# A change to a kernel

A Trainium2 kernel in Tile. Each change is traced through the code before it is run; then its result is given, and at the end why.

## The inputs

The reference program's inputs, by name, type and shape:

~~~text
x: float32 [6250, 256]
src: int32 [200000]
dst: int32 [200000]
L0_gnn_W: float32 [256, 256]
L0_gnn_b: float32 [256]
L0_mix_Wqkv: float32 [768, 256]
L0_mix_ln1_g: float32 [256]
L0_mix_ln1_b: float32 [256]
L0_mix_W1: float32 [256, 256]
L0_mix_b1: float32 [256]
L0_mix_W2: float32 [256, 256]
L0_mix_b2: float32 [256]
L0_mix_ln2_g: float32 [256]
L0_mix_ln2_b: float32 [256]
L0_ffn_gate_w: float32 [256, 8]
L0_ffn_gate_b: float32 [8]
L0_ffn_w1: float32 [8, 256, 1024]
L0_ffn_b1: float32 [8, 1024]
L0_ffn_w2: float32 [8, 1024, 256]
L0_ffn_b2: float32 [8, 256]
~~~

## The kernel

This version passes the check below. Parts that the changes do not touch are left out, as marked.

~~~python
from contextlib import ExitStack
import concourse.bass as bass
import concourse.tile as tile
from concourse import mybir
from concourse._compat import with_exitstack
F32 = mybir.dt.float32
BF16 = mybir.dt.bfloat16
I32 = mybir.dt.int32
U8 = mybir.dt.uint8
FR = mybir.dt.float32r
AF = mybir.ActivationFunctionType
OP = mybir.AluOpType
AX = mybir.AxisListType
PSUM = bass.MemoryType.PSUM
DRAM = bass.MemoryType.DRAM
P = 128
N_NODES = 6250
N_EDGES = 200000
D = 256
NB = 49
TAIL = N_NODES - (NB - 1) * P
# ... lines 22 to 27 left out
SN, ST = 112, 7
# ... lines 29 to 32 left out
GTS = [t for t in range(2, NB - 1) if t % 2 and t % PER < PER - 1]
DTS = [t for t in range(NB) if t not in GTS]
ND = len(DTS)
# ... lines 36 to 38 left out
NG = 44
NL = P - 2 * NG
HID = NB * GN // 2
HW = NB * GN + NB * GN % 2
# ... lines 43 to 46 left out
GB = 9
LAG = 7
AHEAD = 4
SLOTS_A_ROUND = 14
S_RATE = 1.0104
S_LATE = 6
G_EARLY = 8
XIN = 20
FIRST = 1.1
TAILC = 22
ROW = 2 * D + 2
N_EXP = 8
DFF = 1024
# ... lines 60 to 65 stand in the diff
@with_exitstack
def graph_block_kernel(
    ctx: ExitStack,
    tc: tile.TileContext,
    x, src, dst, gnn_w, gnn_b, wqkv_t, ln1_g, ln1_b, w1_t, b1_c, w2_t, b2, ln2_g, ln2_b,
    gate_w, gate_b, fw1, fb1_c, fw2, fb2, out,
):
    nc = tc.nc
    V = nc.vector
    def rows(t):
        return P if t < NB - 1 else TAIL
    def node_rows(ap, t0, n):
        r = rows(t0)
        return ap[t0 * P:t0 * P + n * r, :].rearrange("(t p) d -> p t d", p=r)
    fours = [(t, 4) for t in range(0, NB - 1, 4)] + [(NB - 1, 1)]
    twos = [(t, 2) for t in range(0, NB - 1, 2)] + [(NB - 1, 1)]
    const = ctx.enter_context(tc.tile_pool(name="const", bufs=1))
    keep = ctx.enter_context(tc.tile_pool(name="keep", bufs=1))
    dram = ctx.enter_context(tc.tile_pool(name="dram", bufs=1, space=DRAM))
    def iota(pool, shape, name, pattern, base=0, mult=0, dtype=F32):
        o = pool.tile(shape, dtype, name=name)
        nc.gpsimd.iota(o, pattern=pattern, base=base, channel_multiplier=mult,
                       allow_small_or_imprecise_dtypes=True)
        return o
    g_dram = dram.tile([N_NODES, 2 * D], F32, name="g_dram")
    agg = dram.tile([AGR, D], F32, name="agg")
    deg_dram = dram.tile([AGR, 1], F32, name="deg_dram")
    idx_dram = dram.tile([P, NGC * P], I32, name="idx_dram")
# ... lines 94 to 105 stand in the diff
        if k not in tabs:
            where = (3, 4, 5, 0, 1, 2, 6)[k]
            tabs[k] = big.tile([P, min(8, NB - 8 * k), 2 * D], FR, name="tab", tag=f"T{where}")
            if k == NB // 8:
                V.tensor_copy(tabs[k][:, 0, :].rearrange("p (h d) -> p h d", h=2),
                              zeros.unsqueeze(1).to_broadcast([P, 2, D]))
        return tabs[k], t - 8 * k
    def rows_of(t0, n):
        o, at = table(t0)
        return o[:rows(t0), at:at + n, :]
    def source(t):
# ... lines 117 to 125 stand in the diff
    rwx = ExitStack()
    rw = rwx.enter_context(tc.tile_pool(name="raww", bufs=2, side="right"))
    rps = early.enter_context(tc.tile_pool(name="rawps", bufs=1, space=PSUM))
    kps = early.enter_context(tc.tile_pool(name="kvps", bufs=1, space=PSUM))
    LE = LR * SE
    dl = raw.tile([LP, LE], I32, name="dl")
    for k, (p0, p1) in enumerate(((0, 32), (32, 64), (64, 96), (96, 112), (112, 120), (120, 124), (124, LP))):
        eng = nc.scalar if k % 2 else nc.sync
        eng.dma_start(dl[p0:p1], dst[p0 * LE:p1 * LE].rearrange("(p e) -> p e", e=LE))
    V.memset(x_last, 0.0)
    def load_w(ap, o, name, pool=wpool):
# ... lines 137 to 139 left out
    def x_in(t0, n):
        r = rows(t0)
        return x_last[:r] if t0 == NB - 1 else xs_in[t0 // 16][:r, t0 % 16:t0 % 16 + n, :]
    def load_x(t0, n, eng=nc.sync):
        eng.dma_start(x_in(t0, n), node_rows(x, t0, n))
# ... lines 145 to 152 left out
    nx = raw.tile([LP, 1], I32, name="nx")
# ... lines 154 to 156 left out
    jp = iota(raw, [P, P], "jp", [[1, P]], mult=-1, dtype=I32)
    identr = const.tile([P, P], FR, name="ident")
    ident = identr.bitcast(F32)
    V.tensor_scalar(identr, jp, 0.0, None, op0=OP.is_equal)
    upto = const.tile([P, P], F32, name="upto")
    V.tensor_scalar(upto, jp, 0.0, None, op0=OP.is_ge)
    ones = const.tile([P, P], F32, name="ones")
    V.memset(ones, 1.0)
    pid = iota(const, [P, NB], "pid", [[P, NB]], mult=1)
    valid = const.tile([P, NB], F32, name="valid")
    V.tensor_scalar(valid, pid, float(N_NODES) - 0.5, None, op0=OP.is_lt)
    iota8 = iota(const, [P, N_EXP], "iota8", [[1, N_EXP]])
    iota8p = const.tile([P, N_EXP], F32, name="iota8p")
    V.tensor_scalar(iota8p, iota8, float(N_EXP), None, op0=OP.add)
    rowb = iota(const, [P, P], "rowb", [[1, P]], dtype=BF16)
    hib = iota(const, [P, HW], "hib", [[1, HW]], base=-HID, dtype=BF16)
    nz = SLOTS // P
    blank = raw.tile([P, nz, 2], F32, name="blank")
    V.memset(blank[:, :, 0:1], 0.0)
    V.memset(blank[:, :, 1:2].bitcast(I32), int(FAR))
    zeros = raw.tile([P, D], F32, name="zeros")
    V.memset(zeros, 0.0)
    mv = raw.tile([P, NB, 2], F32, name="mv")
    rstd = keep.tile([P, NB], F32, name="rstd")
    nmr = keep.tile([P, NB], F32, name="nmr")
# ... lines 182 to 187 stand in the diff
    def rsqrt(pool, o, v, add, name, bufs=1):
        r, w = v.shape
        def t(k):
            return pool.tile([P, w], F32, name=f"rs_{k}{name}", tag=f"rs_{k}{name}", bufs=bufs)[:r]
        h, s, y = t("h"), t("s"), t("y")
        V.tensor_scalar(h, v, add, -0.5, op0=OP.add, op1=OP.mult)
        V.tensor_scalar(y.bitcast(I32), h.bitcast(I32), -0.5, float(0x5F3759DF - 2 ** 22 - 2 ** 30),
                        op0=OP.mult, op1=OP.add)
# ... lines 196 to 199 left out
    def rsqrt_by(pool, o, v, add, name):
# ... lines 201 to 203 left out
        V.tensor_scalar(y.bitcast(I32), h.bitcast(I32), -0.5, float(0x5F3759DF - 2 ** 22 - 2 ** 30),
# ... lines 205 to 211 left out
    def bank():
        return mps.tile([P, 512], F32, name="mm", tag="mm")
    def pair(tag, bufs, name):
        return mx.tile([P, 2, D], F32, name=name, tag=tag, bufs=bufs)
    def wide_pair():
        return mx.tile([P, 2, D + 1], F32, name="s", tag="S", bufs=2)
    def turn(s, r, n):
        tp = bank().rearrange("p (c m) -> p c m", c=2)
        for c in range(2):
            for i in range(n):
                nc.tensor.transpose(tp[:, c, i * r:(i + 1) * r], s[:r, i, c * P:(c + 1) * P], ident[:r, :r])
        return tp
# ... lines 224 to 228 left out
    p16i = iota(raw, [P, 1], "p16i", [[0, 1]], mult=1, dtype=I32)
    V.tensor_scalar(p16i, p16i, 15, None, op0=OP.bitwise_and)
    p16 = raw.tile([P, 1], F32, name="p16")
    V.tensor_scalar(p16, p16i, float(LN), None, op0=OP.mult)
    picks = iota(raw, [P, P + LN - 1], "picks", [[1, P + LN - 1]], base=1 - LN)
    V.tensor_scalar(picks, picks, p16, 0.0, op0=OP.subtract, op1=OP.is_equal)
    grp = iota(raw, [P, ST], "grp", [[-16, ST]], mult=1)
    grp2 = raw.tile([P, ST], F32, name="grp2")
    V.tensor_scalar(grp2, grp, 0.0, None, op0=OP.is_ge)
    V.scalar_tensor_tensor(grp, grp, 15.5, grp2, op0=OP.is_lt, op1=OP.mult)
    nxt = raw.tile([P, P], F32, name="nxt")
    V.tensor_scalar(nxt, jp, -1.0, None, op0=OP.is_equal)
    wrap = raw.tile([P, P], F32, name="wrap")
    V.tensor_scalar(wrap, jp, float(P - 1), None, op0=OP.is_equal)
    sel0 = raw.tile([P, P], F32, name="sel0")
    V.tensor_scalar(sel0, ones, pid[:, 0:1], None, op0=OP.mult)
    V.tensor_scalar(sel0, sel0, 0.0, None, op0=OP.is_equal)
    past = iota(raw, [P, NGC, NGB], "past", [[P, NGC], [-EB, NGB]], mult=1)
    V.tensor_scalar(past, past, 0.0, None, op0=OP.is_ge)
# ... lines 248 to 253 left out
    V.tensor_scalar(goff, goff, float(EB), float(P), op0=OP.add, op1=OP.mult)
# ... lines 255 to 259 left out
    V.tensor_tensor(gone, past, onward.unsqueeze(1).to_broadcast([P, NGC, NGB]), op=OP.mult)
# ... lines 261 to 268 left out
    def dense_of(o, v):
# ... lines 270 to 273 left out
        some = o[:, 6:ND - 1].rearrange("p (k s) -> p k s", s=h + 1)
# ... lines 275 to 303 left out
    V.tensor_scalar(size, size, float(GN), None, op0=OP.add)
# ... lines 305 to 309 left out
    V.tensor_scalar(hm2, hmask, 0.0, None, op0=OP.is_ge)
    V.scalar_tensor_tensor(hmask, hmask, 31.0, hm2, op0=OP.is_le, op1=OP.mult)
# ... lines 312 to 321 left out
        nc.sync.dma_start(w, bass.AP(tensor=ap.tensor, offset=ap.offset, ap=[[0, P], [1, n]]))
# ... lines 323 to 356 left out
        for t0, t1 in ((0, 4), (4, 8), *((t, min(NB, t + 8)) for t in range(8, NB, 8))):
# ... lines 358 to 393 left out
    def all_of(g):
        for _ in g:
            pass
    found = {}
    idxs = []
    def sources(c):
        if c < NGC:
            idxs.append(lists.tile([P, P], I32, name="idxc", tag="idxc", bufs=2))
            nc.sync.dma_start(idxs[c], idx_dram[:, c * P:(c + 1) * P])
    def search():
        lastf = raw.tile([LP, LR], F32, name="lastf")
        V.tensor_copy(lastf, dl[:, SE - 1::SE])
        cuts = (0, 4, ST)
# ... lines 407 to 415 left out
        before = big.tile([P, 16, D], F32, name="before", tag="T5")[0:1, :ST, :SN]
        for h, copy in enumerate((V.tensor_copy, nc.scalar.copy)):
# ... lines 418 to 428 left out
        def window(k):
            er = rw.tile([SN, SW], I32, name="er", tag="er", bufs=4)
            nc.gpsimd.indirect_dma_start(
                out=er, out_offset=None, in_=one_by_one[0],
                in_offset=bass.IndirectOffsetOnAxis(ap=at0i[:, k:k + 1], axis=0))
# ... lines 434 to 454 left out
        full = found["full"] = raw.tile([SN, ST], F32, name="full")
        V.tensor_scalar(full, at0, float(N_EDGES - SW) - 0.5, None, op0=OP.is_lt)
        V.scalar_tensor_tensor(full, cnt[:, LN - 1, :], float(SW) - 0.5, full, op0=OP.is_ge, op1=OP.mult)
        V.tensor_tensor(cnt, cnt, at0.unsqueeze(1).to_broadcast([SN, LN, ST]), op=OP.add)
# ... lines 459 to 474 left out
        after = found["after"] = raw.tile([P, NB], F32, name="after")
# ... lines 476 to 485 left out
    def edge_lists():
# ... lines 487 to 528 left out
        V.tensor_tensor(past, past, fd.unsqueeze(1).to_broadcast([P, NGC, NGB]), op=OP.mult)
# ... lines 530 to 538 left out
        def fetch(tiles, r, at):
            for w, a in zip(tiles, one_by_one):
                nc.gpsimd.indirect_dma_start(out=w[:r], out_offset=None, in_=a,
                                             in_offset=bass.IndirectOffsetOnAxis(ap=at, axis=0))
# ... lines 543 to 554 left out
        live = True
        for _ in range(5):
# ... lines 557 to 614 left out
    def leftovers(first, gend):
# ... lines 616 to 651 left out
        for w, a in zip((dstl, srcl), one_by_one):
            nc.gpsimd.indirect_dma_start(out=w, out_offset=None, in_=a,
                                         in_offset=bass.IndirectOffsetOnAxis(ap=edge, axis=0))
# ... lines 655 to 672 left out
        V.tensor_reduce(odd[:SN, 2:3], found["full"], AX.X, OP.add)
# ... lines 674 to 699 left out
        slots = xbuf[t * P:t * P + n * r, :].rearrange("(t p) d -> p t d", p=r)
# ... lines 701 to 703 left out
    def first_passes():
        NGR = len(twos)
        xts, xnts = {}, {}
        late = []
# ... lines 708 to 712 left out
        def normed(gi):
# ... lines 714 to 717 left out
            for i in range(n):
                v = xts[gi][:r, i, :] if gi in xts else x_in(t0 + i, 1)[:, 0, :]
                nc.scalar.activation(xn[:r, i, :D], v, AF.Identity,
                                     bias=nmr[:r, t0 + i:t0 + i + 1], scale=rstd[:r, t0 + i:t0 + i + 1])
            return xn
        def turned(gi, xn):
            t0, n = twos[gi]
            tp = turn(xn, rows(t0), n)
# ... lines 726 to 733 left out
        for gi in range(NGR):
            t0, n = twos[gi]
            r = rows(t0)
            nn = n * r
# ... lines 738 to 790 left out
    with tc.manual_schedule():
# ... lines 792 to 795 left out
        live = [True, True]
# ... lines 797 to 826 left out
        tp = bank()
# ... lines 828 to 840 left out
    with tc.If(flag == 1):
        with tc.tile_pool(name="gp", bufs=1, side="right") as gp:
# ... lines 843 to 868 left out
            def merged(i):
# ... lines 870 to 879 left out
                rep = gp.tile([P, 1], F32, name="rep", tag="rep")
# ... lines 881 to 889 left out
            for c in range(NC):
                turned(c)
                with tc.For_i(0, P, 1) as i:
# ... lines 893 to 895 left out
                    nc.gpsimd.indirect_dma_start(
                        out=deg_dram, out_offset=bass.IndirectOffsetOnAxis(ap=toi, axis=0),
                        in_=ct, in_offset=None, compute_op=OP.add)
            dg2 = gp.tile([P, AGR // P], F32, name="dg2")
            nc.sync.dma_start(dg2, deg_dram.rearrange("(t p) o -> p (t o)", p=P))
            rsqrt(gp, dinv, dg2[:, :NB], 1.0, "g")
            for t0, n in twos:
                r = rows(t0)
                xs = pair("X", 4, "xt")[:r, :n, :]
                nc.sync.dma_start(xs, node_rows(x, t0, n))
# ... lines 906 to 908 left out
                tp = turn(xs, r, n)
                xt = pair("B", 2, "xtg")
                V.tensor_copy(xt[:, :, :n * r], tp[:, :, :n * r])
                for i in range(n):
                    hp = bank()[:r, :D]
                    for h in range(2):
                        nc.tensor.matmul(hp, xt[:, h, i * r:(i + 1) * r], wqkv_s[:, h, 2 * D:],
                                         start=(h == 0), stop=(h == 1))
                    V.tensor_scalar(xs[:, i, :], hp, dinv[:r, t0 + i:t0 + i + 1], None, op0=OP.mult)
                nc.sync.dma_start(node_rows(agg, t0, n), xs)
                all_of(in_parts(t0, n, xs))
                store_rows(t0, n)
            for c in range(NC):
                turned(c)
                with tc.For_i(0, P, 1) as i:
                    eq, toi = merged(i)
                    gi = gp.tile([P, 1], I32, name="gi", tag="gi")
                    V.tensor_copy(gi, sc[:, bass.ds(i, 1)])
                    g3 = gp.tile([P, 2 * D], FR, name="g3", tag="g3")
                    nc.gpsimd.indirect_dma_start(
                        out=g3, out_offset=None, in_=g_dram,
                        in_offset=bass.IndirectOffsetOnAxis(ap=gi, axis=0))
# ... lines 931 to 937 left out
                    nc.gpsimd.indirect_dma_start(
                        out=agg, out_offset=bass.IndirectOffsetOnAxis(ap=toi, axis=0),
                        in_=sm, in_offset=None, compute_op=OP.add)
            for t0, n in twos:
                xs = pair("X", 4, "xt")[:rows(t0), :n, :]
                nc.sync.dma_start(xs, node_rows(agg, t0, n))
                all_of(in_parts(t0, n, xs))
            V.memset(rel, -1.0)
# ... lines 946 to 958 stand in the diff
        def put_sum(t, ps):
            gi, r = t // 2, rows(t)
            if gi not in sums:
                sums[gi] = pair("G", 3, "ag")
            nc.scalar.activation(sums[gi][:r, t % 2, :], ps[:r, :D], AF.Copy, scale=dinv[:r, t:t + 1])
        def put_rest(t, ps):
            r = rows(t)
# ... lines 966 to 968 left out
        def onehots(lists, p):
            o = []
            for h, (name, row, w) in enumerate((("lo", rowb, P), ("hi", hib, HW))):
                one = de.tile([P, 4, w], BF16, name=name, tag=name, bufs=3)
                V.tensor_tensor(one.rearrange("p g (w t) -> p g w t", t=2),
                                row.rearrange("p (w t) -> p w t", t=2).unsqueeze(1).to_broadcast([P, 4, w // 2, 2]),
                                lists[:, h, 4 * p:4 * p + 4, :].unsqueeze(2).to_broadcast([P, 4, w // 2, 2]),
                                op=OP.is_equal)
                o.append(one)
            return o
        def twice(u):
            c, b = divmod(u, TPC)
            two = de.tile([P, 2, NG, 2], BF16, name="two", tag="two")
            nc.scalar.copy(two, hl[:, c, :, b * NG:(b + 1) * NG].unsqueeze(3).to_broadcast([P, 2, NG, 2]))
            return two
        left = ga.tile([P, 2 * D], FR, name="left", tag="left", bufs=1)
        nc.gpsimd.indirect_dma_start(out=left, out_offset=None, in_=g_dram,
                                     in_offset=bass.IndirectOffsetOnAxis(ap=srcl, axis=0))
        def dense():
            mats, made, parts = {}, [], {}
            acc_ps = ohl = None
            half = NG // 4
            def share(p):
                return (p - 1) * NB // (half - 1), p * NB // (half - 1)
            def widened(u, p):
                s0, s1 = share(p)
                o = parts[p] = de.tile([P, 5, P], FR, name="A_r", tag="A_r")
                nc.scalar.copy(o[:, :s1 - s0, :], mats[u][:, s0:s1, :])
            two = twice(0)
            made.append((0, 0, onehots(two, 0)))
            def counted():
                if made and made[0][:2] < (u, p):
                    uu, pp, (lo, hi) = made.pop(0)
                    for i in range(2):
                        g = 4 * pp + 2 * i
                        bp = bps.tile([P, 512], F32, name="bp", tag="bp")
                        both = bp[:, :2 * NB * GN].rearrange("p (s k) -> p s k", k=2 * GN)
                        for h in range(2):
                            nc.tensor.matmul(both[:, :, h * GN:(h + 1) * GN], lo[:, 2 * i + h, :],
                                             hi[:, 2 * i + h, :NB * GN].rearrange("p (s k) -> p s k", k=GN),
                                             start=True, stop=True)
                        if g < NL:
                            nc.scalar.copy(mats[uu][:, :, GN * g:GN * (g + 2)], both)
# ... lines 1012 to 1029 left out
                            mats[u] = de.tile([P, NB, P], U8, name="A", tag="A")
# ... lines 1031 to 1050 left out
        def gather():
            tiles, ohs = {}, {}
            ps = rest = None
            for j in range(NGT + LAG):
                if j < NGT:
                    gt = tiles[j] = ga.tile([P, 2 * D], FR, name="gt", tag="gt")
                    nc.gpsimd.indirect_dma_start(
                        out=gt, out_offset=None, in_=g_dram,
                        in_offset=bass.IndirectOffsetOnAxis(ap=idxs[j // P][:, j % P:j % P + 1], axis=0))
# ... lines 1060 to 1088 left out
        def small(shape, name, bufs=2, dtype=F32):
            return rd.tile(shape, dtype, name=name, tag=name, bufs=bufs)
        def routing(batch, lgt, slots):
            tiles = [(gi, i) for gi in batch for i in range(twos[gi][1])]
# ... lines 1093 to 1153 left out
            for b, (gi, i) in enumerate(tiles):
                r = rows(twos[gi][0])
                ins = nc.gpsimd.indirect_dma_start(
# ... lines 1157 to 1161 left out
        def rounds():
            NGR = len(twos)
            xts, qs, ss, slots = {}, {}, {}, {}
# ... lines 1165 to 1173 left out
            def of(gi):
                t0, n = twos[gi]
                return t0, n, rows(t0)
# ... lines 1177 to 1188 left out
            def norm(o, s, r, i, at, rs, nb):
                nc.scalar.activation(o[:r, i, :], s[:r, i, :], AF.Identity, bias=nb[:r, at:at + 1],
                                     scale=rs[:r, at:at + 1])
            def add_bias(c):
# ... lines 1193 to 1195 left out
            def to_slot(c):
                t0, n, r = of(c)
                slot = slots[c] = rd.tile([P, 2, ROW], F32, name="slot", tag="slot", bufs=3)
# ... lines 1199 to 1211 left out
            def slot_turn(c):
                t0, n, r = of(c)
                tps[c] = turn(slots[c][:, :, :D], r, n)
            def slot_turned(c):
# ... lines 1216 to 1218 left out
            def gate(c):
# ... lines 1220 to 1230 left out
            scale = []
# ... lines 1232 to 1238 left out
            def scaled(a):
                t0, n, r = of(a)
                s = ss[a] = wide_pair()[:, :, :D]
                for i in range(n):
                    nc.scalar.activation(s[:r, i, :], xts[a][:r, i, :], AF.Identity,
                                         bias=nmr[:r, t0 + i:t0 + i + 1], scale=rstd[:r, t0 + i:t0 + i + 1])
# ... lines 1245 to 1266 left out
            def mix_norm(a, at, tiles):
# ... lines 1268 to 1274 left out
            def mix_turned(a):
                t0, n, r = of(a)
                tp = tps.pop("a")
                x1t = x1ts[a] = pair("B", 2, "x1t")
                for h in range(2):
                    nc.scalar.activation(x1t[:, h, :n * r], tp[:, h, :n * r], AF.Identity, bias=be1_c[:, h:h + 1],
                                         scale=g1_c[:, h:h + 1])
            def first(a):
                t0, n, r = of(a)
                hp = hps[a] = bank().rearrange("p (c m) -> p c m", c=2)
# ... lines 1285 to 1288 left out
            def gelu(a):
                t0, n, r = of(a)
                hp = hps.pop(a)
# ... lines 1292 to 1294 left out
            def second(a):
# ... lines 1296 to 1298 left out
                yp = yps[a] = bank().rearrange("p (c m) -> p c m", c=2)
# ... lines 1300 to 1310 left out
            def gain(b):
                t0, n, r = of(b)
                V.tensor_mul(ss[b][:r, :n, :], ss[b][:r, :n, :], ln2_g_s[:r].unsqueeze(1).to_broadcast([r, n, D]))
            def shift(b):
                t0, n, r = of(b)
                V.tensor_add(xts[b][:r, :n, :], xts[b][:r, :n, :], ln2_b_s[:r].unsqueeze(1).to_broadcast([r, n, D]))
            def joined(b):
# ... lines 1318 to 1324 left out
            def start_roots():
                scale.append(roots())
                next(scale[-1])
            def end_roots():
                walk(scale[-1])
            batches = {}
            S_ = SLOTS_A_ROUND
            takes = {c: c + 3 for c in range(TAILC - 1)}
            takes[TAILC - 1] = TAILC + 2
            for a in range(NGR):
# ... lines 1335 to 1342 left out
                at(k + 10, mix_norm, a, 0, (0, 1))
# ... lines 1344 to 1354 left out
                at(k + 11, mix_norm, a, 2, (0, 1))
                at(k + 11, shift, a)
                at(k + 13, gain, a)
                at(k + 14, joined, a)
            for c, r in takes.items():
                k = S_ * r
                needs[k - 2] = c
                at(k - 2, add_bias, c)
# ... lines 1363 to 1365 left out
                at(k + 13, slot_turn, c)
                at(k + 14, slot_turned, c)
                at(k + 15, gate, c)
                if c % 2 == 0:
                    b = batches[c] = [None, None]
                def put_logits(c=c):
                    b = batches[c - c % 2]
                    if b[0] is None:
                        b[0] = small([P, 5, N_EXP], "lgt")
                    logits(c, b[0], 2 * (c % 2))
                at(k + 16, put_logits)
                if c % 2:
                    def begin(c=c):
                        b = batches[c - 1]
# ... lines 1380 to 1386 stand in the diff
                at(S_ * r + 8, start_roots)
                at(S_ * r + 9, end_roots)
            def to_sum(c, first):
# ... lines 1390 to 1407 stand in the diff
                nc.scalar.copy(slot[:r, :n, D:2 * D], xt[:r, :n, :])
            def all_roots():
                all_of(roots())
            tail = {}
            def tail_lists(c):
                tail[c] = small([P, 5, N_EXP], "lgt")
                if c == NGR - 1:
                    V.memset(tail[c], 0.0)
            def tail_logits(c, k, i):
                logits(c, tail[k], i)
            def tail_routing(k, cs):
                tail[k, 0] = routing(cs, tail[k], slots)
            def go(k, times):
                for _ in range(times):
                    walk(tail[k, 0])
            z = S_ * (NGR - 1)
            b0, b1, b2 = TAILC, TAILC + 1, NGR - 1
# ... lines 1425 to 1446 stand in the diff
                while c is not None and any(twos[c][0] + i not in there for i in range(twos[c][1])):
                    yield "wait"
                for f, args in sorted(plan.get(k, []), key=lambda e: e[0] is scaled):
                    f(*args)
                yield
            for b in batches.values():
                all_of(b[1])
        G, Dn, S = gather(), dense(), rounds()
        n_dense = (ND + 1) * (NG // 4)
        ahead = NG // 4
        counts = {"g": 0, "d": 0, "s": 0}
        alive = {"g": G, "d": Dn, "s": S}
        def step(name):
            if name in alive:
                got = next(alive[name], "end")
                if got == "wait":
                    print("WAIT", n, counts)
                if got == "end":
                    del alive[name]
                elif got != "wait":
                    counts[name] += 1
# ... lines 1468 to 1579 stand in the diff
    import numpy as _np
    import concourse.bacc as _bacc
    import concourse.tile as _tile
    from concourse.bass_utils import run_bass_kernel_spmd as _run
    def given(name):
        return _np.asarray(inputs[name])
    arrays = {
# ... lines 1587 to 1591 left out
        "w2_t": given("L0_mix_W2").T, "b2": given("L0_mix_b2"),
        "ln2_g": given("L0_mix_ln2_g"), "ln2_b": given("L0_mix_ln2_b"),
        "gate_w": given("L0_ffn_gate_w"), "gate_b": given("L0_ffn_gate_b"),
        "fw1": given("L0_ffn_w1"), "fb1_c": given("L0_ffn_b1").reshape(64, 128).T,
        "fw2": given("L0_ffn_w2"), "fb2": given("L0_ffn_b2"),
# ... lines 1597 to 1599 left out
    for name in _INS:
        a = _np.ascontiguousarray(arrays[name])
        sent[f"in_{name}"] = a
        args.append(nc.dram_tensor(f"in_{name}", a.shape, mybir.dt.from_np(a.dtype), kind="ExternalInput").ap())
    args.append(nc.dram_tensor("out_0", (N_NODES, D), F32, kind="ExternalOutput").ap())
# ... lines 1605 to 1608 left out
~~~

## The check

Each version is built for the chip and then run in the instruction-level simulator with its race detector on. The run must end, and the outputs must be finite and agree with the reference within bounds. A version can fail by a data race, a semaphore race, a deadlock, NaN or inf, wrong values, a read of memory that it has not written, or a refusal by the build. The simulator fills memory that was never written with NaN and refuses most reads of bytes that still belong to an earlier tile. Tile gives a tile its slot at its first write; tiles of one tag take their slots in the order in which the code first writes them, while other ready work may be reordered; a deadlock over slots is found when the kernel is built.

## Change 1, to the kernel above

~~~diff
--- before.py
+++ after.py
@@ -60,6 +60,7 @@
 CAP = 977
 SLOTS = N_EXP * CAP
 NCT = (CAP + P - 1) // P
+EARLY = 3
 EPS = 1e-5
 MOST = 250
 FAR = 1.0e6
@@ -94,12 +95,16 @@
     q_dram = dram.tile([len(twos), P, 2, 2 * P], F32, name="q_dram")
     xbuf = dram.tile([SLOTS, ROW], F32, name="xbuf")
     main = ExitStack()
-    lists = main.enter_context(tc.tile_pool(name="lists", bufs=1))
+    wpool = main.enter_context(tc.tile_pool(name="wts", bufs=1))
+    mx = main.enter_context(tc.tile_pool(name="mx", bufs=1))
+    mps = main.enter_context(tc.tile_pool(name="mmps", bufs=3, space=PSUM))
+    tables = ExitStack()
+    big = tables.enter_context(tc.tile_pool(name="big", bufs=1))
+    lists = tables.enter_context(tc.tile_pool(name="lists", bufs=1))
     rel = lists.tile([P, NGC * P], BF16, name="rel")
     hl = lists.tile([P, NDC, 2, TPC * NG], BF16, name="hl")
     dsub = lists.tile([P, NB], F32, name="dsub")
     srcl = lists.tile([P, 1], I32, name="srcl")
-    big = main.enter_context(tc.tile_pool(name="big", bufs=1))
     tabs = {}
     def table(t):
         k = t // 8
@@ -117,9 +122,6 @@
         o, at = table(t)
         return o[:, at, :]
     xs_in = [big.tile([P, 16, D], F32, name="x_in", tag=f"T{k}") for k in range(3)]
-    wpool = main.enter_context(tc.tile_pool(name="wts", bufs=1))
-    mx = main.enter_context(tc.tile_pool(name="mx", bufs=1))
-    mps = main.enter_context(tc.tile_pool(name="mmps", bufs=3, space=PSUM))
     early = ExitStack()
     raw = early.enter_context(tc.tile_pool(name="raw", bufs=1, side="right"))
     x_last = raw.tile([P, 1, D], F32, name="x_last")
@@ -182,6 +184,7 @@
     dinv = keep.tile([P, NB], F32, name="dinv")
     kvb = keep.tile([P, 2, 132], F32, name="kvb")
     base = keep.tile([P, N_EXP], F32, name="base")
+    few = keep.tile([P, 1], F32, name="few")
     V.memset(base, 0.0)
     mstat = keep.tile([P, 6, 2], F32, name="mstat")
     V.memset(mstat, 1.0)
@@ -946,13 +949,13 @@
             V.memset(hl, 400.0)
             V.memset(dsub, -FAR)
     early.close()
-    with tc.tile_pool(name="ga", bufs=GB, side="right") as ga, \
-            tc.tile_pool(name="de", bufs=2, side="right") as de, \
-            tc.tile_pool(name="gaps", bufs=2, space=PSUM) as gps, \
-            tc.tile_pool(name="deps", bufs=1, space=PSUM) as dps, \
-            tc.tile_pool(name="bups", bufs=2, space=PSUM) as bps, \
-            tc.tile_pool(name="rounds", bufs=2, side="right") as rd, \
-            tc.manual_schedule():
+    rd = main.enter_context(tc.tile_pool(name="rounds", bufs=2, side="right"))
+    ga = tables.enter_context(tc.tile_pool(name="ga", bufs=GB, side="right"))
+    de = tables.enter_context(tc.tile_pool(name="de", bufs=2, side="right"))
+    gps = tables.enter_context(tc.tile_pool(name="gaps", bufs=2, space=PSUM))
+    dps = tables.enter_context(tc.tile_pool(name="deps", bufs=1, space=PSUM))
+    bps = tables.enter_context(tc.tile_pool(name="bups", bufs=2, space=PSUM))
+    with tc.manual_schedule():
         sums = {}
         there = set()
         scatters = []
@@ -1380,7 +1383,7 @@
                         b[1] = routing([c - 1, c], b[0], slots)
                         walk(b[1])
                     at(k + 17, begin)
-                    soon = (18, 19, 19, 20, 21, 21, 22, 22, 23, 23)
+                    soon = (18, 19, 19, 20, 21, 21, 25, 25, 26, 26)
                     for d in soon if c == TAILC - 1 else (18, 24, 25, 26, 27, 28, 29, 29, 31, 32):
                         at(k + d, lambda c=c: walk(batches[c - 1][1]))
             for r in range(NGR):
@@ -1390,18 +1393,24 @@
                 t0, n, r = of(c)
                 xt = xts[c][:r, :n, :]
                 V.scalar_tensor_tensor(xt, sums.pop(c)[:r, :n, :], 0.0, xt, op0=OP.max, op1=OP.add)
-                nc.sync.dma_start(node_rows(out, t0, n), xt)
                 for i in range(n):
                     stat(xts[c][:r, i, :], r, first + i)
+            def stored(c):
+                t0, n, r = of(c)
+                nc.sync.dma_start(node_rows(out, t0, n), xts[c][:r, :n, :])
+            def lead(times=1):
+                for _ in range(times):
+                    next(begun[0], None)
+            def enough():
+                V.tensor_scalar(few, base[:, 0:1], float(EARLY * P) - 0.5, None, op0=OP.is_lt)
             def filled(c, first):
                 t0, n, r = of(c)
                 if c == TAILC:
                     slot = rd.tile([P, 2, ROW], F32, name="slot", tag="slot", bufs=3)
                 else:
-                    slot = de.tile([P, NB, P], U8, name="A", tag="A").rearrange("p s d -> p (s d)").bitcast(F32)
-                    slot = slot[:, :2 * ROW].rearrange("p (t d) -> p t d", t=2)
+                    slot = begun[1].tile([P, 2, ROW], F32, name="slot", tag="slot")
                 slots[c] = slot
-                xt = xts.pop(c)
+                xt = xts[c]
                 for i in range(n):
                     norm(slot[:, :, :D], xt, r, i, first + i, *scale)
                 V.tensor_copy(slot[:, :n, 2 * D + 1].bitcast(I32), pid[:, t0:t0 + n])
@@ -1425,22 +1434,25 @@
             last = b2
             needs[z + 18], needs[z + 19], needs[z + 27] = b0, b1, b2
             for k, f, *args in (
+                    (16, enough),
                     (18, add_bias, b0), (18, to_sum, b0, 0),
                     (19, mix_stats, last, 2), (19, add_bias, b1),
                     (20, to_sum, b1, 4),
                     (21, start_roots), (22, end_roots),
-                    (23, mix_norm, last, 2, (0, 1)), (24, filled, b0, 0),
-                    (24, gain, last), (24, shift, last), (25, joined, last),
-                    (25, slot_turn, b0), (25, filled, b1, 4), (26, slot_turned, b0),
-                    (26, slot_turn, b1), (26, tail_lists, b0),
-                    (27, gate, b0), (27, add_bias, b2), (27, to_sum, b2, 0), (27, slot_turned, b1),
+                    (23, mix_norm, last, 2, (0, 1)),
+                    (24, gain, last), (24, shift, last), (24, joined, last),
+                    (25, lead), (25, filled, b0, 0), (25, stored, b0), (25, stored, b1),
+                    (26, lead, 2), (26, slot_turn, b0), (26, filled, b1, 4),
+                    (27, slot_turned, b0), (27, lead), (27, slot_turn, b1), (27, tail_lists, b0),
+                    (28, slot_turned, b1), (28, gate, b0), (28, add_bias, b2), (28, to_sum, b2, 0), (28, stored, b2),
                     (28, gate, b1), (28, all_roots),
                     (28, tail_logits, b0, b0, 0), (28, tail_logits, b1, b0, 2),
                     (28, tail_routing, b0, [b0, b1]), (28, go, b0, 2),
-                    (29, filled, b2, 0), (29, slot_turn, b2), (29, slot_turned, b2), (29, gate, b2),
+                    (29, lead, 1), (29, filled, b2, 0), (29, slot_turn, b2), (29, slot_turned, b2),
+                    (29, lead, 1), (29, gate, b2),
                     (29, tail_lists, b2), (29, go, b0, 3), (29, tail_logits, b2, b2, 0),
-                    (29, tail_routing, b2, [b2]), (29, go, b2, 2), (29, go, b0, 6),
-                    (30, go, b2, 2), (30, go, b2, 20)):
+                    (29, lead, 2), (29, tail_routing, b2, [b2]), (29, go, b2, 2), (29, go, b0, 6),
+                    (30, go, b2, 2), (30, lead, 2), (30, go, b2, 1), (30, lead, 3), (30, go, b2, 20), (30, lead, 30)):
                 at(z + k, f, *args)
             for k in range(max(plan) + 1):
                 c = needs.get(k)
@@ -1468,112 +1480,185 @@
                     return True
             return False
         g_rate = (NGT + LAG - 0.8 * ahead) / (n_dense - G_EARLY - ahead)
+        s_end = SLOTS_A_ROUND * (len(twos) - 1) + 25
+        begun = []
         for n in range(n_dense + 1):
             step("d")
-            while counts["s"] < (n - S_LATE) * S_RATE and step("s"):
+            while counts["s"] < min(s_end, (n - S_LATE) * S_RATE) and step("s"):
                 pass
             while counts["g"] < 0.8 * min(n + 1, ahead) + max(0, n + 1 - ahead) * g_rate and step("g"):
                 pass
         print("MAIN", counts, alive.keys())
+        while counts["s"] < s_end:
+            step("s")
+        assert "g" not in alive and "d" not in alive
+    tables.close()
+    slots2 = main.enter_context(tc.tile_pool(name="slots2", bufs=2, side="right"))
+    fw = main.enter_context(tc.tile_pool(name="fw", bufs=2))
+    fa = main.enter_context(tc.tile_pool(name="fa", bufs=2))
+    fc = main.enter_context(tc.tile_pool(name="fc", bufs=1))
+    fps = main.enter_context(tc.tile_pool(name="fps", bufs=2, space=PSUM))
+    fb1_s = fc.tile([P, N_EXP * 8], F32, name="fb1_s")
+    fb2_s = fc.tile([P, N_EXP, D], F32, name="fb2_s")
+    last = CAP - (NCT - 1) * P
+    FF = DFF // P
+    def size_of(i):
+        return P if i < NCT - 1 else last
+    def slots_at(e):
+        xe = fa.tile([P, NCT, ROW], F32, name="xe", tag="xe")
+        who = fa.tile([P, NCT], I32, name="who", tag="who")
+        return xe, who
+    def load_in(e):
+        w1e = fa.tile([P, 2, DFF], F32, name="w1e", tag="w1e")
+        nc.sync.dma_start(w1e, fw1[e].rearrange("(c p) f -> p c f", p=P))
+        return w1e
+    def load_out(e):
+        w2e = fa.tile([P, FF, D], F32, name="w2e", tag="w2e")
+        nc.sync.dma_start(w2e, fw2[e].rearrange("(c p) d -> p c d", p=P))
+        return w2e
+    def load_slots(e, xe, i0, i1):
+        r0 = e * CAP
+        full = min(i1, NCT - 1)
+        if full > i0:
+            nc.sync.dma_start(xe[:, i0:full, :],
+                              xbuf[r0 + i0 * P:r0 + full * P, :].rearrange("(t p) d -> p t d", p=P))
+        if i1 == NCT:
+            nc.sync.dma_start(xe[:last, NCT - 1, :], xbuf[r0 + (NCT - 1) * P:r0 + CAP, :])
+    def owners(xe, who, i0, i1):
+        for a0, a1, r in ((i0, min(i1, NCT - 1), P), (NCT - 1, i1, last)):
+            if a1 > a0:
+                V.tensor_copy(who[:r, a0:a1], xe[:r, a0:a1, 2 * D + 1].bitcast(I32))
+    def turned_in(xe, i0, i1, xet):
+        nn = sum(size_of(i) for i in range(i0, i1))
+        for c in range(2):
+            tp = bank()
+            for i in range(i0, i1):
+                r = size_of(i)
+                nc.tensor.transpose(tp[:, (i - i0) * P:(i - i0) * P + r], xe[:r, i, c * P:(c + 1) * P], ident[:r, :r])
+            nc.scalar.copy(xet[:, c, :nn], tp[:, :nn])
+            yield
+    def columns_of():
+        return fa.tile([P, 2, 512], F32, name="xet", tag="xet", bufs=4)
+    def hidden(e, w1e, xet, at, nn, hm):
+        for f in range(FF):
+            hp = fps.tile([P, 512], F32, name="hpf", tag="hpf", bufs=3)
+            for c in range(2):
+                nc.tensor.matmul(hp[:, :nn], w1e[:, c, f * P:(f + 1) * P], xet[:, c, at:at + nn],
+                                 start=(c == 0), stop=(c == 1))
+            nc.scalar.activation(hm[:, f, :nn], hp[:, :nn], AF.Relu, bias=fb1_s[:, e * 8 + f:e * 8 + f + 1])
+            yield
+    def outcome(e, w2e, xe, hm, i0, some, y):
+        for k, i in enumerate(some):
+            r = size_of(i)
+            yp = fps.tile([P, D], F32, name="ypf", tag="ypf")
+            for f in range(FF):
+                nc.tensor.matmul(yp[:r, :], hm[:, f, (i - i0) * P:(i - i0) * P + r], w2e[:, f, :],
+                                 start=(f == 0), stop=(f == FF - 1))
+            V.tensor_add(y[:r, k, :], yp[:r, :], fb2_s[:r, e, :])
+            nc.scalar.activation(y[:r, k, :], y[:r, k, :], AF.Copy, scale=xe[:r, i, 2 * D:2 * D + 1])
+            yield
+    def put_rows(xe, who, some, y):
+        n = len(some)
+        parts = [(slice(0, n), P)]
+        if some[-1] == NCT - 1:
+            parts = [(slice(0, n - 1), P)] * (n > 1) + [(slice(n - 1, n), last)]
+        fin = fw.tile([P, 2, D], I32, name="fin", tag="fin")
+        rep = fw.tile([P, 2, D], F32, name="rep", tag="rep")
+        neg = fw.tile([P, 2, D], F32, name="neg", tag="neg")
+        for k, r in parts:
+            V.tensor_scalar(fin[:r, k], y[:r, k], 0.0, 0.0, op0=OP.mult, op1=OP.is_equal)
+            V.tensor_scalar(rep[:r, k], y[:r, k], 0.0, 1.0e4, op0=OP.is_gt, op1=OP.mult)
+            V.tensor_scalar(neg[:r, k], y[:r, k], 0.0, -1.0e4, op0=OP.is_lt, op1=OP.mult)
+            V.tensor_add(rep[:r, k], rep[:r, k], neg[:r, k])
+            V.copy_predicated(rep[:r, k], fin[:r, k], y[:r, k])
+            i = some[0] + k.start
+            V.tensor_add(rep[:r, k], rep[:r, k], xe[:r, i:i + k.stop - k.start, D:2 * D])
+        for k, i in enumerate(some):
+            r = size_of(i)
+            ins = nc.gpsimd.indirect_dma_start(
+                out=out, out_offset=bass.IndirectOffsetOnAxis(ap=who[:r, i:i + 1], axis=0),
+                in_=rep[:r, k, :], in_offset=None, bounds_check=N_NODES - 1, oob_is_err=False)
+            tc.declare_no_dep(ins.ins, group="rows", reason="each slot has a row of its own")
+            tc.add_to_no_dep_group("rows", ins.ins)
+    def group(e, w1e, w2e, xe, who, xet, at, i0, i1, late=False):
+        hm = fw.tile([P, FF, 512], F32, name="hm", tag="hm")
+        yield from hidden(e, w1e, xet, at, sum(size_of(i) for i in range(i0, i1)), hm)
+        ended = []
+        for j in range(i0, i1, 2):
+            some = list(range(j, min(j + 2, i1)))
+            y = fw.tile([P, 2, D], F32, name="y", tag="y")
+            yield from outcome(e, w2e, xe, hm, i0, some, y)
+            if late:
+                ended.append((some, y))
+            else:
+                put_rows(xe, who, some, y)
+        for some, y in ended:
+            put_rows(xe, who, some, y)
+    wt = {}
+    def begin_first():
+        xe, who = slots_at(0)
+        w1e = load_in(0)
+        load_slots(0, xe, 0, EARLY)
+        nc.sync.dma_start(fb1_s, fb1_c)
+        w2e = load_out(0)
+        nc.sync.dma_start(fb2_s.rearrange("p e d -> p (e d)"),
+                          bass.AP(tensor=fb2.tensor, offset=fb2.offset, ap=[[0, P], [1, N_EXP * D]]))
+        wt[0] = w1e, w2e, xe, who
+        wt[1] = load_in(1), load_out(1)
+        yield
+        xet = columns_of()
+        yield from turned_in(xe, 0, EARLY, xet)
+        owners(xe, who, 0, EARLY)
+        yield from group(0, w1e, w2e, xe, who, xet, 0, 0, EARLY, late=True)
+    with tc.manual_schedule():
+        begun[:] = [begin_first(), slots2]
         while "s" in alive:
             step("s")
+    counts = fc.tile([1, N_EXP + 1], I32, name="counts")
+    V.tensor_copy(counts[:, :N_EXP], base[0:1, :])
+    V.tensor_copy(counts[:, N_EXP:], few[0:1, :])
+    held = nc.values_load_multi_w_load_instructions(counts[0:1, :], min_val=0, max_val=N_NODES)[1]
+    def prepare(e):
+        if e == 0:
+            w1e, w2e, xe, who = wt[0]
+            cuts, parts = ((EARLY, EARLY + 2), (EARLY + 2, NCT)), ((EARLY, EARLY + 4), (EARLY + 4, NCT))
+        else:
+            w1e, w2e = wt.pop(1) if e == 1 else (load_in(e), load_out(e))
+            xe, who = slots_at(e)
+            cuts = parts = (0, 4), (4, NCT)
+        for c in cuts:
+            load_slots(e, xe, *c)
+        for c in cuts:
+            owners(xe, who, *c)
+        xets = {}
+        for i0, i1 in parts:
+            xet = columns_of()
+            all_of(turned_in(xe, i0, i1, xet))
+            for i in range(i0, i1):
+                xets[i] = xet, (i - i0) * P
+        return w1e, w2e, xe, who, xets
+    def rest_of(e, have, i0, i1):
+        w1e, w2e, xe, who, xets = have
+        all_of(group(e, w1e, w2e, xe, who, *xets[i0], i0, i1))
+    have = prepare(0)
+    for e in range(N_EXP):
+        steps = ((3, 5), (5, 7), (7, NCT)) if e == 0 else ((0, 4), (4, 5), (5, 6), (6, NCT))
+        rest_of(e, have, *steps[0])
+        coming = prepare(e + 1) if e + 1 < N_EXP else None
+        if e == 0:
+            with tc.If(held[N_EXP] == 1):
+                w1e, w2e, xe, who, _ = have
+                load_slots(0, xe, 0, EARLY)
+                owners(xe, who, 0, EARLY)
+                xet = columns_of()
+                all_of(turned_in(xe, 0, EARLY, xet))
+                all_of(group(0, w1e, w2e, xe, who, xet, 0, 0, EARLY))
+        with ExitStack() as deeper:
+            for i0, i1 in steps[1:]:
+                deeper.enter_context(tc.If(held[e] > i0 * P))
+                rest_of(e, have, i0, i1)
+        have = coming
     main.close()
-    with tc.tile_pool(name="fa", bufs=2) as fa, tc.tile_pool(name="fw", bufs=2) as fw, \
-            tc.tile_pool(name="fc", bufs=1) as fc, \
-            tc.tile_pool(name="fps", bufs=2, space=PSUM) as fps:
-        counts = fc.tile([1, N_EXP], I32, name="counts")
-        V.tensor_copy(counts, base[0:1, :])
-        fb1_s = fc.tile([P, N_EXP * 8], F32, name="fb1_s")
-        nc.scalar.dma_start(fb1_s, fb1_c)
-        fb2_s = fc.tile([P, N_EXP, D], F32, name="fb2_s")
-        nc.scalar.dma_start(fb2_s.rearrange("p e d -> p (e d)"),
-                            bass.AP(tensor=fb2.tensor, offset=fb2.offset, ap=[[0, P], [1, N_EXP * D]]))
-        last = CAP - (NCT - 1) * P
-        held = nc.values_load_multi_w_load_instructions(counts[0:1, :], min_val=0, max_val=N_NODES)[1]
-        def size_of(i):
-            return P if i < NCT - 1 else last
-        def prepare(e, ahead=None):
-            w1e = fa.tile([P, 2, DFF], F32, name="w1e", tag="w1e")
-            w2e = fa.tile([P, DFF // P, D], F32, name="w2e", tag="w2e")
-            if e == 1:
-                V.tensor_copy(w1e[:1, 0, :1], ahead[:1, 2, :1])
-                V.tensor_copy(w2e[:1, 0, :1], ahead[:1, 2, :1])
-            nc.sync.dma_start(w1e, fw1[e].rearrange("(c p) f -> p c f", p=P))
-            nc.sync.dma_start(w2e, fw2[e].rearrange("(c p) d -> p c d", p=P))
-            xe = fa.tile([P, NCT, ROW], F32, name="xe", tag="xe")
-            r0 = e * CAP
-            for i0, i1 in ((0, 2), (2, 4), (4, NCT - 1)) if e == 0 else ((0, 4), (4, NCT - 1)):
-                nc.sync.dma_start(xe[:, i0:i1, :],
-                                  xbuf[r0 + i0 * P:r0 + i1 * P, :].rearrange("(t p) d -> p t d", p=P))
-            nc.sync.dma_start(xe[:last, NCT - 1, :], xbuf[r0 + (NCT - 1) * P:r0 + CAP, :])
-            who = fa.tile([P, NCT], I32, name="who", tag="who")
-            for i0, i1, r in ((0, 4, P), (4, NCT - 1, P), (NCT - 1, NCT, last)):
-                V.tensor_copy(who[:r, i0:i1], xe[:r, i0:i1, 2 * D + 1].bitcast(I32))
-            xets = []
-            for i0 in range(0, NCT, 4):
-                xet = fa.tile([P, 2, 512], F32, name="xet", tag="xet", bufs=4)
-                for c in range(2):
-                    tp = fps.tile([P, 512], F32, name="tpf", tag="tpf")
-                    for i in range(i0, i0 + 4):
-                        r = size_of(i)
-                        nc.tensor.transpose(tp[:, (i - i0) * P:(i - i0) * P + r],
-                                            xe[:r, i, c * P:(c + 1) * P], ident[:r, :r])
-                    nn = sum(size_of(i) for i in range(i0, i0 + 4))
-                    nc.scalar.copy(xet[:, c, :nn], tp[:, :nn])
-                xets.append(xet)
-            return w1e, w2e, xe, who, xets
-        def group(e, have, i0, i1):
-            w1e, w2e, xe, who, xets = have
-            xet, at = xets[i0 // 4], i0 % 4 * P
-            tiles = [(i, size_of(i)) for i in range(i0, i1)]
-            nn = sum(r for _, r in tiles)
-            hm = fw.tile([P, DFF // P, 512], F32, name="hm", tag="hm")
-            for f in range(DFF // P):
-                hp = fps.tile([P, 512], F32, name="hpf", tag="hpf", bufs=3)
-                for c in range(2):
-                    nc.tensor.matmul(hp[:, :nn], w1e[:, c, f * P:(f + 1) * P], xet[:, c, at:at + nn],
-                                     start=(c == 0), stop=(c == 1))
-                nc.scalar.activation(hm[:, f, :nn], hp[:, :nn], AF.Relu,
-                                     bias=fb1_s[:, e * 8 + f:e * 8 + f + 1])
-            for j in range(0, len(tiles), 2):
-                pair = tiles[j:j + 2]
-                y = fw.tile([P, 2, D], F32, name="y", tag="y")
-                for k, (i, r) in enumerate(pair):
-                    yp = fps.tile([P, D], F32, name="ypf", tag="ypf")
-                    for f in range(DFF // P):
-                        nc.tensor.matmul(yp[:r, :], hm[:, f, (i - i0) * P:(i - i0) * P + r], w2e[:, f, :],
-                                         start=(f == 0), stop=(f == DFF // P - 1))
-                    V.tensor_add(y[:r, k, :], yp[:r, :], fb2_s[:r, e, :])
-                    nc.scalar.activation(y[:r, k, :], y[:r, k, :], AF.Copy, scale=xe[:r, i, 2 * D:2 * D + 1])
-                parts = [(slice(0, len(pair)), P)] if pair[-1][1] == P else [(slice(0, 1), P), (slice(1, 2), last)]
-                fin = fw.tile([P, 2, D], I32, name="fin", tag="fin")
-                rep = fw.tile([P, 2, D], F32, name="rep", tag="rep")
-                neg = fw.tile([P, 2, D], F32, name="neg", tag="neg")
-                for k, r in parts:
-                    V.tensor_scalar(fin[:r, k], y[:r, k], 0.0, 0.0, op0=OP.mult, op1=OP.is_equal)
-                    V.tensor_scalar(rep[:r, k], y[:r, k], 0.0, 1.0e4, op0=OP.is_gt, op1=OP.mult)
-                    V.tensor_scalar(neg[:r, k], y[:r, k], 0.0, -1.0e4, op0=OP.is_lt, op1=OP.mult)
-                    V.tensor_add(rep[:r, k], rep[:r, k], neg[:r, k])
-                    V.copy_predicated(rep[:r, k], fin[:r, k], y[:r, k])
-                    i = pair[0][0] + k.start
-                    V.tensor_add(rep[:r, k], rep[:r, k], xe[:r, i:i + k.stop - k.start, D:2 * D])
-                for k, (i, r) in enumerate(pair):
-                    ins = nc.gpsimd.indirect_dma_start(
-                        out=out, out_offset=bass.IndirectOffsetOnAxis(ap=who[:r, i:i + 1], axis=0),
-                        in_=rep[:r, k, :], in_offset=None, bounds_check=N_NODES - 1, oob_is_err=False)
-                    tc.declare_no_dep(ins.ins, group="rows", reason="each slot has a row of its own")
-                    tc.add_to_no_dep_group("rows", ins.ins)
-        have = prepare(0)
-        for e in range(N_EXP):
-            group(e, have, 0, 4)
-            coming = prepare(e + 1, have[2]) if e + 1 < N_EXP else None
-            with tc.If(held[e] > 4 * P):
-                group(e, have, 4, 5)
-                with tc.If(held[e] > 5 * P):
-                    group(e, have, 5, 6)
-                    with tc.If(held[e] > 6 * P):
-                        group(e, have, 6, NCT)
-            have = coming
 _INS = ["x", "src", "dst", "gnn_w", "gnn_b", "wqkv_t", "ln1_g", "ln1_b", "w1_t", "b1_c", "w2_t", "b2",
         "ln2_g", "ln2_b", "gate_w", "gate_b", "fw1", "fb1_c", "fw2", "fb2"]
 def kernel(**inputs):
~~~

### Trace

**Step 1, inventory in diff order.**
- `EARLY = 3` is new.
- Pools `wts`, `mx`, `mmps` move ahead of `big` and `lists`; the latter two go into a new stack `tables`.
- `few` [P,1] is added in `keep`.
- `rounds` goes into `main`; `ga`, `de` and three PSUM pools go into `tables`.
- `soon` offsets grow to 25 and 26.
- `to_sum` loses its store, which becomes `stored`. `lead` and `enough` are new. `filled` takes its slot from `begun[1]`.
- The tail plan interleaves `lead` with the last rounds.
- The main loop stops rounds at `s_end`; `tables.close()` follows, then pools `slots2`, `fw`, `fa`, `fc`, `fps`.
- The expert code is split. `begin_first` does tiles 0..2 of expert 0, `prepare` cuts expert 0 at 3 and 7, and an `If` on `held[N_EXP]` redoes tiles 0..2. Deeper Ifs are entered through an `ExitStack`.

**Step 2, PSUM.** Does the main phase fit eight banks? `mmps` 3, `gaps` 2, `deps` 1 and `bups` 2 give 8. After `tables.close()`, 3 banks remain for `mmps`; `hpf` has 3 and `ypf` has 2, again 8. Exactly full, and legal.

**Step 3, SBUF after the close.** The new pools per partition:
- `fa`: `xe` 2·8·514·4 = 32896, `w1e` 2·8192, `w2e` 2·8192, `xet` 4·4096, `who` 64, total 82112.
- `fw`: `hm` 2·16384, and `y`, `fin`, `rep`, `neg` 2·2048 each, total 49152.
- `fc`: 256 + 8192 + about 36.
- `slots2`: 2·4112 = 8224.

The total is near 148000. What was closed holds at least `big` 6·16384 + 2048 = 100352, `ga` 10·2048 = 20480 and `de` about 23.8 KB, plus `lists`, where `hl` and `rel` take several KB more. The new set replaces roughly the same amount. Constants behind `lists` are left out, so the margin is not exact, but nothing printed shows an overflow.

**Step 4, the stop at `s_end`.** `s_end` = 14·24 + 25 = 361 and z = 336. Plan entries 0..360 run first, so z+24 is done and z+25 is next. The first `lead` is at z+25, and `begun[:]` is filled before that step is taken. The first `begun[1]` use, `filled(b1)`, is at z+26. Names are bound in time.

**Step 5, `begin_first` interleaved.** Its yields are 1 after the loads, 2 from `turned_in`, 8 from `hidden` and 3 from `outcome`. Do three banks of tag `mm` suffice? At 26 both `turned_in` banks are written and copied within the generator step, before `slot_turn(b0)`. At 27, `slot_turned(b0)` precedes `slot_turn(b1)`. The order closes this. With `late=True` two `y` tiles are held, j = 0 and j = 2, and `y` has two slots. That closes too. The final `lead` 30 drains the generator.

**Step 6, early read of `xbuf`.** The loads of slots 0..383 come before the tail scatters. `enough` compares `base[:,0]` with 383.5 and sets `few` when expert 0 had fewer than 384 rows. The redo is guarded by `held[N_EXP] == 1`. By value this is coherent. Column 8 of `counts` is written from `few` before the load.

**Step 7, weight slots.** `w1e` first writes: expert 0, expert 1 (both in `begin_first`), then expert 2 in `prepare(2)`, which is called during e = 1 after every expert 0 use has been traced. `prepare(1)` pops `wt[1]`, so it allocates none. `xe`: expert 0, expert 1, expert 2, the same pattern. Both are fine.

**Step 8, tag `xet`, four slots.** Does the redo block upset the rotation? Allocations in first-write order:
- #1: `begin_first`, tiles 0..2.
- #2: `prepare(0)`, part (3, 7).
- #3: `prepare(0)`, part (7, 8).
- `rest_of(0, have, 3, 5)` reads #2.
- #4: `prepare(1)`, part (0, 4).
- #5: `prepare(1)`, part (4, 8). It takes the slot of #1, whose last reader is the `hidden` of `begin_first`, already past.
- #6: inside `tc.If(held[N_EXP] == 1)`, `xet = columns_of()`, first written by `nc.scalar.copy(xet[:, c, :nn], tp[:, :nn])`.

At #6 the four slots hold #2, #3, #4 and #5. Which of them is free?
- #2 is read again by `rest_of(e, have, i0, i1)` for step (5, 7): `xets[5]` is #2 at column 256.
- #3 is read for step (7, 8).
- #4 and #5 are expert 1's columns, read only at e = 1.

All remaining readers stand after the redo block, in the `deeper` Ifs or the next expert. #6 therefore needs a release that only later code brings.

**Step 9, can reordering rescue it?** The redo `If` is scheduled as one discrete unit, and the readers of #2 in (5, 7) are in another, later `If`. Instructions inside cannot mix with those outside, and the second control-flow block comes after the first. Even if expert 1's tiles were considered, their readers include `rest_of(1, ...)`, later still. Whether the branch would be taken at run time does not matter: the block is traced and allocated at build time. The wait is circular: the redo's copy waits for #2, and #2's last matmul waits for the redo block to be passed.

**Step 10, ordinary experts.** For e ≥ 1 there is no redo: `prepare(e+1)` takes two `xet` slots beside the two of e, four in total. Expert 2's pair, #7 and #8, would reuse expert 0's slots once finished. Only the redo at e = 0 is one slot short.

**Step 11, remaining places.** In the redo, `put_rows` scatters to `out` in the no-dependency group "rows" although `begin_first` may have written the same rows. The stated reason, "each slot has a row of its own", fails between those two passes. That could be a write-write race, but only if the branch is taken and the build is past. `hm`, `fin`, `rep` and `neg` are each finished within a group, so two slots serve them. The legality of `copy_predicated` and the copies is unchanged in shape.

**Step 12, weighing.** The certain fault is the fifth simultaneously live `xet` in a tag of four, met at scheduling time, before any simulation. The possible race on `out` ranks behind it. The forecast is a slot deadlock found while the kernel is built.

Verdict before the run: it deadlocks (chance of passing: 5 in 100).

### Result

The version deadlocked.

~~~text
DeadlockException: Deadlock detected!
Tile w1e_19199 (needed by I-19200, InstDMACopy from kernel.py::1513) is waiting for a slot of tag 'w1e' (without tag= or offset=, a tile's tag is its name) of pool 'fa' (bufs=2); all of that tag's slots are held by w1e_18338, w1e_18345.
Tile w2e_19201 (needed by I-19202, InstDMACopy from kernel.py::1517) is waiting for a slot of tag 'w2e' (without tag= or offset=, a tile's tag is its name) of pool 'fa' (bufs=2); all of that tag's slots are held by w2e_18342, w2e_18347.
Tile xe_19203 (needed by I-19205, InstDMACopy from kernel.py::1523) is waiting for a slot of tag 'xe' (without tag= or offset=, a tile's tag is its name) of pool 'fa' (bufs=2); all of that tag's slots are held by xe_18336, xe_18817.
Tile xet_18854 (needed by I-18851, BassTileConditionalBlock from kernel.py::1649) is waiting for a slot of tag 'xet' (without tag= or offset=, a tile's tag is its name) of pool 'fa' (bufs=4); all of that tag's slots are held by xet_18726, xet_18739, xet_18825, xet_18838.
If the tiles on a line above must be live at the same time, raise bufs= for their tag or give some of them another tag.
  line 1690, in kernel: with _tile.TileContext(nc) as tc:
~~~

## Trying a fix

Step 8 found it: xet_18854, needed by the conditional block at line 1649, is its #6, and the four xet slots hold #2 to #5. The w1e, w2e and xe waits concern expert 2 and follow. Tracing the redo before prepare(1) needs no fifth slot.

~~~diff
--- before.py
+++ after.py
@@ -1645,5 +1645,4 @@
         steps = ((3, 5), (5, 7), (7, NCT)) if e == 0 else ((0, 4), (4, 5), (5, 6), (6, NCT))
         rest_of(e, have, *steps[0])
-        coming = prepare(e + 1) if e + 1 < N_EXP else None
         if e == 0:
             with tc.If(held[N_EXP] == 1):
@@ -1654,4 +1653,5 @@
                 all_of(turned_in(xe, 0, EARLY, xet))
                 all_of(group(0, w1e, w2e, xe, who, xet, 0, 0, EARLY))
+        coming = prepare(e + 1) if e + 1 < N_EXP else None
         with ExitStack() as deeper:
             for i0, i1 in steps[1:]:
~~~

The redo takes the fourth xet slot and frees it when the block ends. Expert 1's two tiles then take the slots of begin_first and of the redo, beside expert 0's two. No space is added. The rewrite of who in the redo waits for the first scatters, so repeated rows are ordered. The remaining risk is a fault in the left-out scatter code or the early xbuf reads, which the deadlock may have hidden. Chance of passing: 72 in 100.

The patched version passed the check.

The pass confirms the cause: with the redo traced before `prepare(1)`, four `xet` slots suffice. The patch cures the fault without more space, and keeps the early start and the redo. It gives up tracing expert 1's slot loads and transposes ahead of the redo block; expert 1's weights are still loaded in `begin_first`. The run does not show whether the redo branch was taken, and the patched version was not run on a chip.

## Why change 1 failed

A slot frees only after its tile's last use, and a conditional block is passed as one unit, so a tile in it may take a free slot or one freed by code before the block, but not one that only code held behind the block frees. The message names the block as the waiter and the four tiles that hold the slots; that their last readers stand after the block is read from the code. Before the change no block that stood between a prefetch and its use allocated an `xet` tile of its own: two experts with two tiles each filled the four slots exactly.

On a chip. The build stops while the instructions are being ordered, so no program exists and nothing reaches a chip.

The trace in hindsight. The forecast was right. Step 8 decided it by numbering the `xet` allocations up to #6 and naming the later readers of #2 to #5. The counts of 82112, 49152, 361 and column 256 recompute. Step 9 leaned on the block being a unit, which the message bears out by naming the conditional block as the waiter. Step 3's space margin rested partly on left-out constants; the patched version, with the same pools, builds, so that doubt is settled. Step 11's repeated scatters are ordered by another path: the redo's `owners` rewrites `who`, which the scatters of `begin_first` read as offsets, so it waits for them although the group "rows" drops the direct edge. Whether the redo branch ran is not shown.

To carry over. When a conditional redo block is inserted after a prefetch, number that tag's tiles in first-write order and count those whose readers come after the block and cannot be reordered ahead of it; with every slot so held, a fresh tile inside it deadlocks, whether or not the branch would be taken.
